# Two-layer graph attention with time encoding, batch norm, residual and layer norm

A Trainium2 kernel in Tile, and a series of changes to it. Each change is traced through the code, then its result is given.

`ordered` takes the edges in `NC` = 104 chunks of `CE` = 1024, the last one padded, and each chunk serves up to 64 nodes times 2 heads on 128 lanes in four groups of 32. For each chunk `conv` gathers feature rows by indirect DMA, encodes the edge times on VectorE and ScalarE in the first convolution, and turns features on TensorE. It then scores, weighs by `Exp`, sums with `gather_sums`, divides, and multiplies by the value weights. Rotating tiles of the `load`, `work` and `small` pools and of the PSUM pools `p_tr`, `p_s` and `p_a` carry the chunks, and semaphores derived from the tile accesses order the engines. Batch statistics of the first convolution set the scale and shift for the second, whose rows are normalised and stored to `out`.

## The inputs

The reference program's inputs, by name, type and shape:

~~~text
x: float32 [6250, 128]
src: int32 [106250]
dst: int32 [106250]
edge_attr_64: float32 [106250, 64]
edge_weight: float32 [106250]
node_vec: float32 [6250]
L0_gnn_time_w: float32 [32]
L0_gnn_time_b: float32 [32]
L0_gnn_Wq1: float32 [128, 128]
L0_gnn_bq1: float32 [128]
L0_gnn_Wk1: float32 [128, 128]
L0_gnn_bk1: float32 [128]
L0_gnn_Wv1: float32 [128, 128]
L0_gnn_bv1: float32 [128]
L0_gnn_We1: float32 [96, 128]
L0_gnn_Ws1: float32 [128, 128]
L0_gnn_bs1: float32 [128]
L0_gnn_Wq2: float32 [128, 128]
L0_gnn_bq2: float32 [128]
L0_gnn_Wk2: float32 [128, 128]
L0_gnn_bk2: float32 [128]
L0_gnn_Wv2: float32 [128, 128]
L0_gnn_bv2: float32 [128]
L0_gnn_We2: float32 [96, 128]
L0_gnn_Ws2: float32 [128, 128]
L0_gnn_bs2: float32 [128]
L0_gnn_bn_g: float32 [128]
L0_gnn_bn_b: float32 [128]
~~~

## The kernel

This version passes the check below. Parts that the changes do not touch are left out, as marked.

~~~python
from contextlib import ExitStack
import concourse.bass as bass
import concourse.tile as tile
from concourse import mybir
from concourse._compat import with_exitstack
F32 = mybir.dt.float32
I32 = mybir.dt.int32
AF = mybir.ActivationFunctionType
OP = mybir.AluOpType
AX = mybir.AxisListType
P = 128
D = 128
H = 2
C = D // H
MSG = 64
TD = 32
ED = TD + MSG
GT = 4
GE = GT * P
LOG_GE = 9
RW = MSG + 3
MASKED = -3.0e38
LOWEST = -1.0e38
EPS = 1e-5
COS = (
# ... lines 26 to 29 left out
PI_A = 6.28125
PI_B = 0.0019340515136718750
PI_C = 1.2556659146019495e-06
ROUND = 12582912.0
HALF_PI = 1.5707963267948966
T = 8
CE = T * P
NN = P // H
NQ = 4
GN = NN // NQ
GH = P // NQ
QE = CE // NQ
NC = 104
NG = NQ * NC
EW = ED + 1
BITS = 8
PAD = 1 << 13
EC = ED + 2 * BITS
FW = 1 + D + EC
APART = 2.0 ** 120
HIGHEST = 2.0 ** 119
ROOT = D ** -0.5
LN_EXP = 6
SWITCH = NC - 3
@with_exitstack
def general(ctx: ExitStack, tc: tile.TileContext, x, src, dst, edge_attr_64, edge_weight, node_vec,
            time_w, time_b, conv1, conv2, bn_g, bn_b, out):
    nc = tc.nc
    N = x.shape[0]
    E = src.shape[0]
    NB = -(-N // P)
    NP = NB * P
    NF = N // P
    NR = N - NF * P
    EP = next(p for p in range(P, 0, -1) if E % p == 0)
    EC = E // EP
    G = E // GE + NB
    const = ctx.enter_context(tc.tile_pool(name="const", bufs=1))
    dram = ctx.enter_context(tc.tile_pool(name="dram", bufs=1, space=bass.MemoryType.DRAM))
    rec_d = dram.tile([G * GE, RW], F32, name="rec_d")
    eat_d = dram.tile([G, ED, GE], F32, name="eat_d")
    kv1_d = dram.tile([NP, 2 * D + 1], F32, name="kv1_d")
    kv2_d = dram.tile([NP, 2 * D], F32, name="kv2_d")
    qt1_d = dram.tile([NP, P], F32, name="qt1_d")
    qt2_d = dram.tile([NP, P], F32, name="qt2_d")
    agg1_d = dram.tile([NP, D], F32, name="agg1_d")
    agg2_d = dram.tile([NP, D], F32, name="agg2_d")
    jp = const.tile([P, P], I32, name="jp")
    nc.gpsimd.iota(jp, pattern=[[1, P]], base=0, channel_multiplier=-1)
    ident = const.tile([P, P], F32, name="ident")
    nc.vector.tensor_scalar(ident, jp, 0.0, None, op0=OP.is_equal)
    before = const.tile([P, P], F32, name="before")
    nc.vector.tensor_scalar(before, jp, 0.0, None, op0=OP.is_gt)
    ones = const.tile([P, P], F32, name="ones")
    nc.vector.memset(ones, 1.0)
    row = const.tile([P, 1], F32, name="row")
    nc.gpsimd.iota(row, pattern=[[0, 1]], base=0, channel_multiplier=1, allow_small_or_imprecise_dtypes=True)
    row1 = const.tile([P, 1], F32, name="row1")
    nc.vector.tensor_scalar(row1, row, 1.0, None, op0=OP.add)
    def bcast(name, ap, n):
        t = const.tile([P, n], F32, name=name)
        nc.sync.dma_start(t, bass.AP(tensor=ap.tensor, offset=ap.offset, ap=[[0, P], [1, n]]))
        return t
    def column(name, ap):
        t = const.tile([P, 1], F32, name=name)
        nc.sync.dma_start(t, ap.rearrange("(p a) -> p a", a=1))
        return t
    order = ctx.enter_context(ExitStack())
    op = order.enter_context(tc.tile_pool(name="order", bufs=1))
    dsti = op.tile([EP, EC], I32, name="dsti")
    nc.sync.dma_start(dsti, dst.rearrange("(p j) -> p j", j=EC))
    srci = op.tile([EP, EC], I32, name="srci")
    nc.sync.dma_start(srci, src.rearrange("(p j) -> p j", j=EC))
    ew = op.tile([EP, EC], F32, name="ew")
    nc.sync.dma_start(ew, edge_weight.rearrange("(p j) -> p j", j=EC))
    xall = const.tile([P, NB, D], F32, name="xall")
# ... lines 106 to 109 left out
    nv = const.tile([P, NB], F32, name="nv")
# ... lines 111 to 115 left out
    for c, w in ((1, conv1), (2, conv2)):
        wq = const.tile([P, D], F32, name=f"wq{c}")
        nc.sync.dma_start(wq, w["Wq"])
        wkvs = const.tile([P, 3, D], F32, name=f"wkvs{c}")
        bkvs = const.tile([P, 3, D], F32, name=f"bkvs{c}")
# ... lines 121 to 124 left out
        we = const.tile([ED, D], F32, name=f"we{c}")
        nc.sync.dma_start(we, w["We"])
        bq = column(f"bq{c}", w["bq"])
        bqs = const.tile([P, 1], F32, name=f"bqs{c}")
# ... lines 129 to 137 left out
    zeros = op.tile([P, step], F32, name="zeros")
# ... lines 139 to 142 left out
    hi_i = op.tile([EP, EC], I32, name="hi_i")
    nc.vector.tensor_scalar(hi_i, dsti, 7, None, op0=OP.arith_shift_right)
    lo_i = op.tile([EP, EC], I32, name="lo_i")
    nc.vector.tensor_scalar(lo_i, dsti, P - 1, None, op0=OP.bitwise_and)
    hi = op.tile([EP, EC], F32, name="hi")
    nc.vector.tensor_copy(hi, hi_i)
    lo1 = op.tile([EP, EC], F32, name="lo1")
    nc.vector.tensor_scalar(lo1, lo_i, 1.0, None, op0=OP.add)
    srcf = op.tile([EP, EC], F32, name="srcf")
    nc.vector.tensor_copy(srcf, srci)
    with tc.tile_pool(name="ow", bufs=2) as ow, tc.tile_pool(name="ops", bufs=1, space=bass.MemoryType.PSUM) as ops:
        per = op.tile([EP, NB], F32, name="per")
        for b in range(NB):
            oh = ow.tile([EP, EC], F32, name="oh")
            nc.vector.tensor_scalar(oh, hi, float(b), None, op0=OP.is_equal, op1=OP.add, accum_out=per[:, b:b + 1])
        pre = ops.tile([EP, NB], F32, name="pre")
        nc.tensor.matmul(pre, before[:EP, :EP], per, start=True, stop=True)
        tot = ops.tile([P, NB], F32, name="tot")
        nc.tensor.matmul(tot, ones[:EP, :], per, start=True, stop=True)
        ng_i = op.tile([P, NB], I32, name="ng_i")
        nc.vector.tensor_scalar(ng_i, tot, float(GE - 1), None, op0=OP.add)
        ng_j = op.tile([P, NB], I32, name="ng_j")
        nc.vector.tensor_scalar(ng_j, ng_i, LOG_GE, None, op0=OP.arith_shift_right)
        ng = op.tile([P, NB], F32, name="ng")
        nc.vector.tensor_scalar(ng, ng_j, 1.0, None, op0=OP.max)
        sgi = op.tile([P, NB], F32, name="sgi")
        nc.vector.tensor_tensor_scan(sgi, ones[:, :NB], ng, 0.0, OP.mult, OP.add)
        sg = op.tile([P, NB], F32, name="sg")
        nc.vector.tensor_sub(sg, sgi, ng)
        off = op.tile([EP, NB], F32, name="off")
        nc.vector.scalar_tensor_tensor(off, sg[:EP], float(GE), pre, op0=OP.mult, op1=OP.add)
        gi = op.tile([P, G], F32, name="gi")
        nc.gpsimd.iota(gi, pattern=[[1, G]], base=0, channel_multiplier=0, allow_small_or_imprecise_dtypes=True)
        blk = op.tile([P, G], F32, name="blk")
# ... lines 177 to 179 left out
        rows = const.tile([P, G], I32, name="rows")
        nc.vector.tensor_scalar(rows, blk, float(P), row, op0=OP.mult, op1=OP.add)
        same = const.tile([P, G], F32, name="same")
        nc.vector.memset(same[:, 0:1], 0.0)
        nc.vector.tensor_tensor(same[:, 1:], blk[:, 1:], blk[:, :G - 1], OP.is_equal)
        fresh = const.tile([P, G], F32, name="fresh")
        nc.vector.tensor_scalar(fresh, same, 1.0, -LOWEST, op0=OP.subtract, op1=OP.mult)
        posf = op.tile([EP, EC], F32, name="posf")
        nc.vector.memset(posf, -1.0)
        for b in range(NB):
            oh = ow.tile([EP, EC], F32, name="oh")
            nc.vector.tensor_scalar(oh, hi, float(b), None, op0=OP.is_equal)
            run = ow.tile([EP, EC], F32, name="run")
            nc.vector.tensor_tensor_scan(run, ones[:EP, 0:1].to_broadcast([EP, EC]), oh, off[:, b:b + 1],
                                         OP.mult, OP.add)
            hit = ow.tile([EP, EC], F32, name="hit")
            nc.vector.tensor_mul(hit, run, oh)
            nc.vector.tensor_add(posf, posf, hit)
        pos = op.tile([EP, EC], I32, name="pos")
        nc.vector.tensor_copy(pos, posf)
    skip = const.tile([P, NB, D], F32, name="skip")
    def project(c, b0, n, hT, kv_d, qt_d, work, psum):
        wq, bqs, wkvs, bkvs, _ = wt[c]
        w = 2 * D + (c == 1)
        pq = psum.tile([P, GE], F32, name="pq", tag="pq")
        nc.tensor.matmul(pq[:, :n * P], wq, hT, start=True, stop=True)
        qs = work.tile([P, 4, P], F32, name="qs", tag="qs")
# ... lines 207 to 209 left out
        kv = work.tile([P, 4, w], F32, name=f"kv{c}", tag="kv")
        for i in range(n):
            pk = psum.tile([P, 3, D], F32, name="pk", tag="pk")
# ... lines 213 to 218 left out
    with tc.tile_pool(name="pw", bufs=2) as pw, tc.tile_pool(name="pps", bufs=2, space=bass.MemoryType.PSUM) as pps:
        for b0 in range(0, NB, 4):
            n = min(4, NB - b0)
            pt = pps.tile([P, GE], F32, name="pt")
            for i in range(n):
                nc.tensor.transpose(pt[:, i * P:(i + 1) * P], xall[:, b0 + i, :], ident)
            xt = pw.tile([P, GE], F32, name="xt")
# ... lines 226 to 229 left out
    with tc.tile_pool(name="rw", bufs=3) as rwp:
        for j0 in range(0, EC, ecols):
            js = slice(j0, j0 + ecols)
            r = rwp.tile([EP, ecols, RW], F32, name="r")
# ... lines 234 to 244 left out
    srcs = const.tile([P, G, GT], I32, name="srcs")
    dloc = const.tile([P, G, GT], F32, name="dloc")
    def encode(r, kv, work):
        def t3(name):
            return work.tile([P, GT, TD], F32, name=name)
        shape = [P, GT, TD]
        rel = work.tile([P, GT], F32, name="rel")
# ... lines 252 to 267 left out
    def conv(c, kv_d, qt_d, agg_d):
        we = wt[c][4]
        w = 2 * D + (c == 1)
        with ExitStack() as cs:
            load = cs.enter_context(tc.tile_pool(name=f"load{c}", bufs=3))
            work = cs.enter_context(tc.tile_pool(name=f"work{c}", bufs=3))
            state = cs.enter_context(tc.tile_pool(name=f"state{c}", bufs=2))
            p_tr = cs.enter_context(tc.tile_pool(name=f"p_tr{c}", bufs=3, space=bass.MemoryType.PSUM))
            p_s = cs.enter_context(tc.tile_pool(name=f"p_s{c}", bufs=2, space=bass.MemoryType.PSUM))
            p_pt = cs.enter_context(tc.tile_pool(name=f"p_pt{c}", bufs=2, space=bass.MemoryType.PSUM))
            p_av = cs.enter_context(tc.tile_pool(name=f"p_av{c}", bufs=1, space=bass.MemoryType.PSUM))
            m = state.tile([P, H], F32, name="m")
            nc.vector.memset(m, LOWEST)
            den = state.tile([P, H], F32, name="den")
            nc.vector.memset(den, 0.0)
            acc = state.tile([P, H, C], F32, name="acc")
            nc.vector.memset(acc, 0.0)
            def front(g):
                rowsg = rows[:, g:g + 1]
                eat = load.tile([ED, GE], F32, name="eat")
                if c == 1:
                    r = load.tile([P, GT, TD + RW], F32, name="r")
# ... lines 290 to 294 left out
                qt = load.tile([P, P], F32, name="qt")
                nc.gpsimd.indirect_dma_start(out=qt, out_offset=None, in_=qt_d,
                                             in_offset=bass.IndirectOffsetOnAxis(ap=rowsg, axis=0))
                kv = load.tile([P, GT, w], F32, name="kv")
# ... lines 299 to 301 left out
                if c == 1:
                    encode(r, kv, work)
                    pe = p_tr.tile([P, GE], F32, name="pe", tag="tr")
# ... lines 305 to 308 left out
                pf = p_tr.tile([P, GT, D], F32, name="pf", tag="tr")
                for t in range(GT):
                    nc.tensor.matmul(pf[:, t, :], eat[:, t * P:(t + 1) * P], we, start=True, stop=True)
                kve = work.tile([P, GT, 2, D], F32, name="kve")
                nc.vector.tensor_add(kve, kv[:, :, :2 * D].rearrange("p t (a d) -> p t a d", a=2),
                                     pf[:, :, None, :].to_broadcast([P, GT, 2, D]))
                pk = p_tr.tile([P, GE], F32, name="pk", tag="tr")
                for t in range(GT):
                    nc.tensor.transpose(pk[:, t * P:(t + 1) * P], kve[:, t, 0, :], ident)
                kt = work.tile([P, GE], F32, name="kt")
                nc.scalar.copy(kt, pk)
                pd = p_tr.tile([P, GE], F32, name="pd", tag="tr")
                for t in range(GT):
                    nc.tensor.transpose(pd[:, t * P:(t + 1) * P], dloc[:, g, t:t + 1].to_broadcast([P, P]), ident)
                mask = work.tile([P, GE], F32, name="mask")
                nc.vector.tensor_scalar(mask, pd, row1, MASKED, op0=OP.not_equal, op1=OP.mult)
                return qt, kve, kt, mask
            def back(g, qt, kve, kt, mask):
                nonlocal m, den, acc
                rowsg = rows[:, g:g + 1]
                s = work.tile([P, H, GE], F32, name="s")
                top = work.tile([P, H], F32, name="top")
                for h in range(H):
                    ps = p_s.tile([P, GE], F32, name="ps")
# ... lines 333 to 335 left out
                mp = work.tile([P, H], F32, name="mp")
                nc.vector.tensor_scalar(mp, m, same[:, g:g + 1], fresh[:, g:g + 1], op0=OP.mult, op1=OP.add)
                m = state.tile([P, H], F32, name="m")
                nc.vector.tensor_max(m, mp, top)
                neg = work.tile([P, H], F32, name="neg")
                nc.vector.tensor_scalar(neg, m, -1.0, None, op0=OP.mult)
                drop = work.tile([P, H], F32, name="drop")
                nc.vector.tensor_add(drop, mp, neg)
                keep = work.tile([P, H], F32, name="keep")
                nc.scalar.activation(keep, drop, AF.Exp)
                nc.vector.tensor_scalar(keep, keep, same[:, g:g + 1], None, op0=OP.mult)
                sums = work.tile([P, H], F32, name="sums")
                pv = p_av.tile([P, H, C], F32, name="pv")
                for h in range(H):
                    nc.scalar.activation(s[:, h, :], s[:, h, :], AF.Exp, bias=neg[:, h:h + 1],
                                         accum_out=sums[:, h:h + 1])
                    pp = p_pt.tile([P, GT, P], F32, name="pp")
                    for t in range(GT):
                        nc.tensor.transpose(pp[:, t, :], s[:, h, t * P:(t + 1) * P], ident)
                    pt = work.tile([P, GT, P], F32, name="pt")
# ... lines 356 to 360 left out
                den = state.tile([P, H], F32, name="den")
# ... lines 362 to 364 left out
                acc = state.tile([P, H, C], F32, name="acc")
                nc.vector.tensor_mul(acc, old, keep[:, :, None].to_broadcast([P, H, C]))
                nc.vector.tensor_add(acc, acc, pv)
                inv = work.tile([P, H], F32, name="inv")
                nc.vector.tensor_scalar(inv, den, 1e-30, None, op0=OP.max)
                nc.vector.reciprocal(inv, inv)
                res = work.tile([P, D], F32, name="res")
# ... lines 372 to 380 left out
    with ExitStack() as bs:
        one = bs.enter_context(tc.tile_pool(name="bn1", bufs=1))
        pw = bs.enter_context(tc.tile_pool(name="bnw", bufs=2))
        pps = bs.enter_context(tc.tile_pool(name="bnp", bufs=2, space=bass.MemoryType.PSUM))
        hT = one.tile([P, NP], F32, name="hT")
        for b0 in range(0, NB, 4):
            n = min(4, NB - b0)
            a = pw.tile([P, 4, D], F32, name="a")
            nc.sync.dma_start(a[:, :n], agg1_d[b0 * P:(b0 + n) * P, :].rearrange("(b p) d -> p b d", p=P))
            nc.vector.tensor_add(a[:, :n], a[:, :n], skip[:, b0:b0 + n])
            pt = pps.tile([P, GE], F32, name="pt")
# ... lines 392 to 394 left out
        mu = one.tile([P, 1], F32, name="mu")
# ... lines 396 to 398 left out
        sq = one.tile([P, N], F32, name="sq")
        var = one.tile([P, 1], F32, name="var")
        nc.scalar.activation(sq, hT[:, :N], AF.Square, accum_out=var)
        nc.vector.tensor_scalar(var, var, 1.0 / N, EPS, op0=OP.mult, op1=OP.add)
        std = one.tile([P, 1], F32, name="std")
        nc.scalar.activation(std, var, AF.Sqrt)
        scale = one.tile([P, 1], F32, name="scale")
# ... lines 406 to 413 left out
    with tc.tile_pool(name="ln", bufs=2) as ln:
        nb = 7
        for b0 in range(0, NB, nb):
            n = min(nb, NB - b0)
            shape = [P, n, D]
            y = ln.tile([P, nb, D], F32, name="y")[:, :n]
# ... lines 420 to 422 left out
            mean = ln.tile([P, nb], F32, name="mean")[:, :n]
# ... lines 424 to 426 left out
            sq = ln.tile([P, nb, D], F32, name="sq")[:, :n]
            nc.scalar.activation(sq, y, AF.Square)
            var = ln.tile([P, nb], F32, name="var")[:, :n]
# ... lines 430 to 441 left out
def load_features(nc, pl, x, node_vec):
    N = x.shape[0]
    NF = N // P
    NR = N - NF * P
    rows = pl.rows = pl.hT[:, :NF * (1 + D)].rearrange("p (b d) -> p b d", d=1 + D)
    pl.cuts = list(zip(range(0, NF, 12), [*range(12, NF, 12), NF]))
    nc.sync.dma_start(pl.times, node_vec[:NF * P].rearrange("(p b) -> p b", b=NF))
    for i, (b0, b1) in enumerate(pl.cuts):
        nc.sync.dma_start(rows[:, b0:b1, 1:], x[:NF * P, :].rearrange("(p b) d -> p b d", b=NF)[:, b0:b1])
        if i == 0:
            nc.sync.dma_start(pl.rest[:NR, 1:], x[NF * P:N, :])
            nc.sync.dma_start(pl.rest[:NR, 0:1], node_vec[NF * P:N].rearrange("(p a) -> p a", a=1))
def pass_features(nc, pl, dram, N):
    NF = pl.rows.shape[1]
    pl.xv_d = dram.tile([N, 1 + D], F32, name="xv_d")
    to = pl.xv_d[:NF * P, :].rearrange("(p b) d -> p b d", b=NF)
    for i, (b0, b1) in enumerate(pl.cuts):
        nc.vector.tensor_copy(pl.rows[:, b0:b1, 0], pl.times[:, b0:b1])
        nc.sync.dma_start(to[:, b0:b1], pl.rows[:, b0:b1])
        if i == 0:
            nc.sync.dma_start(pl.xv_d[NF * P:N, :], pl.rest[:N - NF * P])
        yield
def room(nc, pl, const, c, w, brief=None):
    wq, wk = ((brief or const).tile([P, D], F32, name=f"{name}{c}") for name in ("fwq", "fwk"))
    web, ws = (const.tile([P, D], F32, name=f"{name}{c}") for name in ("fwe", "fws"))
    bq, bk = (const.tile([P, 1], F32, name=f"{name}{c}") for name in ("fbq", "fbk"))
    nc.gpsimd.memset(web[ED:], 0.0)
    pl.raw[c] = (wq, wk, web, bq, bk)
    pl.web[c] = web
    pl.ws[c] = ws
    return ((wq, w["Wq"]), (wk, w["Wk"]), (web[:ED], w["We"]), (bq, w["bq"].rearrange("(p a) -> p a", a=1)),
            (bk, w["bk"].rearrange("(p a) -> p a", a=1)), (web[ED:EW], w["bv"].rearrange("(a d) -> a d", a=1)),
            (ws, w["Ws"]))
def load_column(eng, const, name, ap):
    t = const.tile([P, 1], F32, name=name)
    eng.dma_start(t, ap.rearrange("(p a) -> p a", a=1))
    return t
def broadcast(nc, const, name, ap, n):
    t = const.tile([P, n], F32, name=name)
    nc.sync.dma_start(t, bass.AP(tensor=ap.tensor, offset=ap.offset, ap=[[0, P], [1, n]]))
    return t
def load_others(nc, pl, const, conv2, bn_g, bn_b):
    for i, (to, ap) in enumerate(pl.later):
        nc.sync.dma_start(to, ap)
        if i % 2:
            yield
    pl.bs2 = broadcast(nc, const, "fbs2", conv2["bs"], D)
    yield
    pl.bng = load_column(nc.sync, const, "fbng", bn_g)
    pl.bnb = load_column(nc.sync, const, "fbnb", bn_b)
    yield
def matrices(nc, pl, c, const, bank, brief=None):
    wq, wk, web, bq, bk = pl.raw[c]
    turned = []
    for i, w in enumerate((wq, wk, web)):
        pt = bank()
        nc.tensor.transpose(pt, w, pl.ident)
        t = (brief or const).tile([P, P], F32, name=f"ftr{c}{i}")
# ... lines 500 to 508 left out
    for i, kt in enumerate((wkt, wett)):
        for h in range(H):
# ... lines 511 to 513 left out
            a = const.tile([P, P], F32, name=f"fm{c}{h}{i}")
# ... lines 515 to 517 left out
            b = const.tile([P, 1], F32, name=f"fb{c}{h}{i}")
# ... lines 519 to 523 left out
def codes(nc, pl, const, mw, bank):
    cn = mw.tile([P, P], F32, name="fcn")
    nc.vector.memset(cn, 0.0)
    bits = mw.tile([P, BITS], I32, name="fnbits")
    nc.vector.tensor_tensor(bits, pl.lanes.to_broadcast([P, BITS]), pl.bitm, OP.bitwise_and)
    nc.vector.tensor_scalar(cn[:, ED:ED + BITS], bits, 0.0, APART, op0=OP.not_equal, op1=OP.mult)
    nc.vector.tensor_scalar(cn[:, ED + BITS:EC], bits, 0.0, APART, op0=OP.is_equal, op1=OP.mult)
    pt = bank()
    nc.tensor.transpose(pt, cn, pl.ident)
    pl.code = const.tile([P, P], F32, name="fcode")
    nc.vector.tensor_copy(pl.code, pt)
def tables(nc, pl, c, fT, b0, work, bank):
    o = work.tile([P, GE, H, 2], F32, name="fo", tag="fo", bufs=1)
    for i, (a, b) in enumerate(pl.mats[c]):
        pg = bank()
        pl.step = nc.tensor.matmul(pg, a, fT, start=True, stop=True)
        if i == 2 * H:
            skip = work.tile([P, GE], F32, name="fskip", tag="fskip", bufs=1)
# ... lines 542 to 552 left out
def turn_features(nc, pl, mp, N):
    xT = pl.xT
    NF = pl.rows.shape[1]
    nc.vector.memset(xT[:, N:], 0.0)
    lanes = xT[:, :NF * P].rearrange("d (p b) -> d b p", b=NF)
    for b0 in range(0, NF, 4):
        n = min(4, NF - b0)
        px = mp.tile([P, 4, P], F32, name="fpx")
# ... lines 561 to 564 left out
    if N > NF * P:
        px = mp.tile([P, 4, P], F32, name="fpx")
# ... lines 567 to 569 left out
def ordered(ctx: ExitStack, tc: tile.TileContext, pl, x, dst, edge_attr_64, conv2, bn_g, bn_b, out):
    nc = tc.nc
    N = x.shape[0]
    E = dst.shape[0]
    NP = pl.NP
    hT = pl.hT
    ident, wv, web, tw, tb = pl.ident, pl.wv, pl.web, pl.tw, pl.tb
    const = ctx.enter_context(tc.tile_pool(name="fconst", bufs=1))
    dram = ctx.enter_context(tc.tile_pool(name="fdram", bufs=1, space=bass.MemoryType.DRAM))
    h_d = dram.tile([N + NN, D], F32, name="h_d")
    hn_d = dram.tile([N, D], F32, name="hn_d")
    at_round = [0]
    stats = const.tile([P, -(-N // GE), 6], F32, name="fstats")
    res_d = dram.tile([NP, D], F32, name="res_d")
    ea_d = dram.tile([NC, P, T * EC], F32, name="ea_d")
    et_d = dram.tile([NC, EC, CE], F32, name="et_d")
    xT = pl.xT = const.tile([P, NP], F32, name="fxT")
    def bounds(j):
        return max(0, N - GN * (NG - j)), min(N - GN if j % NQ else N - NN, GN * j)
    def window(k, g):
        if k == NC - 1:
            return range(2 * g - 3, 2 * g + 1)
        return range(max(2 * g - 1, 0 if k == 0 else -1), 2 * g + 2 + (k == g == 0))
    whole = (E - (NC - 1) * CE) // P
    qpi = const.tile([P, 1], F32, name="qpi")
    nc.vector.memset(qpi, HALF_PI)
    eps = const.tile([NN, 1], F32, name="feps")
    nc.vector.memset(eps, EPS)
    place_of = pl.place_of
    target = const.tile([P, NC], F32, name="ftarget")
    def targets():
        lane = const.tile([P, NQ], F32, name="flane")
        nc.vector.tensor_copy(lane[:, 0:1], pl.lanes)
        nc.vector.memset(lane[:, 1:2], 0.0)
        for i in range(1, NQ):
            nc.vector.tensor_scalar(lane[:, 2:3], lane[:, 0:1], GH * i - 0.5, -float(GH), op0=OP.is_gt, op1=OP.mult)
            nc.vector.tensor_add(lane[:, 1:2], lane[:, 1:2], lane[:, 2:3])
        nc.vector.tensor_add(lane[:, 3:4], lane[:, 0:1], lane[:, 1:2])
        own = lane[:, 3:4]
        nbq = pl.nbf[:, :NG].rearrange("a (c i) -> a c i", i=NQ)
        away = const.tile([1, 2, NQ, NC], F32, name="faway")
        for i in range(NQ):
            nc.vector.tensor_sub(away[:, 0, i], nbq[:, :, i], nbq[:, :, 0])
        nc.vector.tensor_sub(away[:, 1].rearrange("a i c -> a c i"), pl.nbf[:, 1:].rearrange("a (c i) -> a c i", i=NQ), nbq)
        pg = pl.bank().rearrange("p (i c) -> p i c", c=P)
        for i in range(2):
            for q in range(NQ):
                nc.tensor.matmul(pg[q * GH:(q + 1) * GH, i, :NC], pl.ones[0:1, :GH], away[:, i, q], start=True, stop=True)
        none = const.tile([P, NC], F32, name="fnone")
        nc.vector.tensor_scalar(none, pg[:, 1, :NC], float(H), own, op0=OP.mult, op1=OP.is_le)
        nc.vector.tensor_scalar(target, pg[:, 0, :NC], float(H), own, op0=OP.mult, op1=OP.add)
        nc.vector.scalar_tensor_tensor(target, none, float(P), target, op0=OP.mult, op1=OP.add)
    AHEAD = 4
    SINGLE, LATE = 43, 85
    def encoded(j):
        return j - 3 if SINGLE <= j < LATE else j - 2
    RAW = 6
    hidden = list(range(-(-N // GE)))
    def conv(c, extra, first_blocks=None):
        cs = ExitStack()
        load = cs.enter_context(tc.tile_pool(name=f"fload{c}", bufs=6 if c else AHEAD + 3))
        work = cs.enter_context(tc.tile_pool(name=f"fwork{c}", bufs=2))
        small = cs.enter_context(tc.tile_pool(name=f"fsmall{c}", bufs=3))
        p_tr = cs.enter_context(tc.tile_pool(name=f"fp_tr{c}", bufs=4, space=bass.MemoryType.PSUM))
        p_s = cs.enter_context(tc.tile_pool(name=f"fp_s{c}", bufs=2, space=bass.MemoryType.PSUM))
        p_a = cs.enter_context(tc.tile_pool(name=f"fp_a{c}", bufs=2, space=bass.MemoryType.PSUM))
        pl.bank = lambda: p_tr.tile([P, GE], F32, name="fpg", tag="tr")
        together = mybir.DependencyInfo(mybir.DependencyClass.Sync, mybir.DependencyReason.DATA)
        ets = [pl.xT[:EC, i * CE:(i + 1) * CE] for i in range(AHEAD + 2)]
        ch = {}
        outgoing = []
        def send(n=1):
            for _ in range(min(n, len(outgoing))):
                to, rows = outgoing.pop(0)
                nc.sync.dma_start(to, rows)
        groups = [slice(g * GH, (g + 1) * GH) for g in range(NQ)]
        done = []
        def fetch(k):
# ... lines 648 to 656 left out
            s.f = load.tile([P, T * FW], F32, name="ff")
# ... lines 658 to 671 left out
            s.tab = load.tile([P, NN * H, 2], F32, name="ftab")
            for g, r in enumerate(groups):
                nc.sync.dma_start(s.tab[:, r], pl.tab_d[c][:, bass.ds(s.nb[g], GN)].rearrange("p n h w -> p (n h) w"))
            if c == 0:
                s.skip = load.tile([P, NN], F32, name="fsk", bufs=AHEAD + 4)
                nc.sync.dma_start(s.skip, pl.skip_d[:, bass.ds(s.nb[0], NN)])
            if c:
                s.et = ets[k % len(ets)]
                nc.sync.dma_start(s.et, et_d[k])
                s.r = load.tile([NN, D], F32, name="fr", bufs=7)
                nc.sync.dma_start(s.r, res_d[bass.ds(s.nb[0], NN), :])
                send()
        def mark(k):
            e = ch[k].e
            bits = small.tile([P, T, BITS], I32, name="fbits")
            nc.vector.tensor_tensor(bits, pl.dsts[:, :, k:k + 1].to_broadcast([P, T, BITS]),
                                    pl.bitm[:, None, :].to_broadcast([P, T, BITS]), OP.bitwise_and)
            nc.vector.tensor_scalar(e[:, :, ED:ED + BITS], bits, 0.0, None, op0=OP.is_equal)
            nc.vector.tensor_scalar(e[:, :, ED + BITS:], bits, float(NN), None, op0=OP.min)
        def gather(k, rows, behind=None):
            f = ch[k].x
            for t in rows:
                if k == NC - 1 and t > whole:
                    continue
                row = nc.gpsimd.indirect_dma_start(
                    out=f[:, t, :D + 1 - c], out_offset=None, in_=(h_d[:N, :] if k < RAW else hn_d) if c else pl.xv_d,
                    in_offset=bass.IndirectOffsetOnAxis(ap=pl.srcs[:, t, k:k + 1], axis=0))
                if behind is not None:
                    tc.add_manual_dep(row.ins, behind.ins.name, together, reason="the row gathers of a chunk keep TensorE's pace")
                    behind = None
        shape = [P, T, TD]
        def lead(k):
            return 3 if c else AHEAD
        def yield_first(bring):
            if not c:
                bring(range(T))
                return
            bring(range(5))
            bring(range(5, T), pl.step)
            first_blocks()
        def hide(n):
            step = None
            for b0 in hidden[:n]:
                step = put_rows(hn_d, b0, *turned_rows(b0, small.tile([P, GE // P, P], F32, name="fhn", bufs=4)))
            del hidden[:n]
            return step
        args, turned = [], []
        def encode(k):
            s = ch[k]
            if not args:
                args.append(work.tile([P, 2, T, TD], F32, name="farg"))
            arg = args[0][:, len(args) - 1]
            args.append(k)
            rel = work.tile([P, T], F32, name="frel")
            turn = work.tile(shape, F32, name="fturns")
            nc.vector.tensor_sub(rel, s.x[:, :, 0], pl.ew[:, :, k])
            nc.vector.tensor_mul(arg, rel[:, :, None].to_broadcast(shape), tw[:, None, :].to_broadcast(shape))
            nc.vector.tensor_add(arg, arg, tb[:, None, :].to_broadcast(shape))
            nc.vector.tensor_scalar(turn, arg, INV_2PI, 0.25, op0=OP.mult, op1=OP.add)
            nc.vector.tensor_scalar(turn, turn, ROUND, ROUND, op0=OP.add, op1=OP.subtract)
            for part in (PI_A, PI_B, PI_C):
                nc.vector.scalar_tensor_tensor(arg, turn, -part, arg, op0=OP.mult, op1=OP.add)
            nc.vector.tensor_scalar(arg, arg, -3 * HALF_PI, HALF_PI, op0=OP.max, op1=OP.min)
        def sine():
            arg, *of = args
            args.clear()
            for i, k in enumerate(of):
                nc.scalar.activation(ch[k].e[:, :, :TD], arg[:, i], AF.Sin, bias=qpi)
            turned.extend(of)
        def place():
            for k in turned:
                nc.sync.dma_start(ea_d[k], ch[k].f[:, :T * EC])
            turned.clear()
        def turn_in(k, u):
            s = ch[k]
            if u == 0:
                s.ft = work.tile([P, CE], F32, name="fft")
                if c == 0:
                    s.et = work.tile([EC, CE], F32, name="fet")
            px = p_tr.tile([P, GE], F32, name="fpx", tag="tr")
            for t in range(4):
                last = nc.tensor.transpose(px[:, t * P:(t + 1) * P], s.x[:, u * 4 + t, 1 - c:1 - c + D], ident)
            if c and k < RAW:
                nc.scalar.activation(s.ft[:, u * GE:(u + 1) * GE], px, AF.Relu, bias=pl.shift, scale=pl.scale)
            else:
                nc.scalar.copy(s.ft[:, u * GE:(u + 1) * GE], px)
            if c:
                return last
            pe = p_tr.tile([P, GE], F32, name="fpe", tag="tr")
            for t in range(4):
                last = nc.tensor.transpose(pe[:EC, t * P:(t + 1) * P], s.e[:, u * 4 + t], ident)
            nc.scalar.copy(s.et[:, u * GE:(u + 1) * GE], pe[:EC])
            if u:
                nc.sync.dma_start(et_d[k], s.et)
            return last
        def score(k):
            s = ch[k]
            n = len(window(k, 0)) * P
            s.ps = p_s.tile([P, GE], F32, name="fps")[:, :n]
            todo = []
            for g, r in enumerate(groups):
                tiles, at = window(k, g), 0
                for own in (False, True):
                    part = [t for t in tiles if (t >= 0) == own]
                    for i in range(2 if part else 0):
                        todo.append((at, g, r, s if own else s.behind, i, tiles.index(part[0]) * P, part[0] % T * P, len(part) * P))
                        at += len(part) * P
            steps = []
            for _, _, r, of, i, to, at, n in sorted(todo, key=lambda one: one[:2]):
                kd = EC if i else D
                steps.append(nc.tensor.matmul(s.ps[r, to:to + n], s.tab[:kd, r, i], (of.et if i else of.ft)[:kd, at:at + n],
                                              start=i == 0, stop=i == 1))
            half, step = steps[NQ - 1], steps[-1]
            return half, step
        def lowest(k):
            s = ch[k]
            low = small.tile([P, 1], F32, name="flow")
            nc.vector.tensor_reduce(low, s.ps, AX.X, OP.min)
            s.bias = small.tile([P, 1], F32, name="fm")
            nc.vector.tensor_scalar(s.bias, low, HIGHEST, None, op0=OP.min)
        def weigh(k):
            s = ch[k]
            s.s = work.tile([P, GE], F32, name="fs")
            nc.scalar.activation(s.s[:, :s.ps.shape[1]], s.ps, AF.Exp, bias=s.bias, scale=-1.0)
        def turn_weights(k):
            s = ch[k]
            s.pt = work.tile([P, GE], F32, name="fpt")
            n = len(window(k, 0))
            pp = p_tr.tile([P, GE], F32, name="fppt", tag="tr")
            for t in range(n):
                last = nc.tensor.transpose(pp[:, t * P:(t + 1) * P], s.s[:, t * P:(t + 1) * P], ident)
            nc.scalar.copy(s.pt[:, :n * P], pp[:, :n * P])
            return last
        def gather_sums(k):
            s = ch[k]
            bank = p_a.tile([P, 2, 2 * P], F32, name="fpa")
            s.pa = bank[:, 0]
            s.po = bank[:, 1].rearrange("p (i n) -> p i n", i=2)
            tiles = [window(k, g) for g in range(NQ)]
            n = len(tiles[0])
            steps = []
            for t in range(n):
                for g, r in enumerate(groups):
                    i = tiles[g][t]
                    f = (s if i >= 0 else s.behind).f
                    at = i % T * EC
                    both = bass.AP(tensor=f.tensor, offset=f.offset + at,
                                   ap=[f.ap[0], [T * EC + i % T * (1 + D) + 1 - c - at, 2], [1, D]])
                    steps.append(nc.tensor.matmul(s.pa[r].rearrange("p (a d) -> p a d", a=2),
                                                  s.pt[:, t * P + g * GH:t * P + (g + 1) * GH], both,
                                                  start=t == 0, stop=t == n - 1))
            return steps[3], steps[7], steps[-1]
        def divide(k):
            s = ch[k]
            inv = small.tile([P, 1], F32, name="finv")
            nc.vector.tensor_scalar(inv, s.pa[:, ED:EW], 1e-30, None, op0=OP.max)
            nc.vector.reciprocal(inv, inv)
            s.a = small.tile([P, 2 * P], F32, name="fa", bufs=2)
            nc.vector.tensor_scalar(s.a, s.pa, inv, None, op0=OP.mult)
            s.sel = small.tile([P, P], F32, name="fsel", bufs=2)
            nc.vector.tensor_scalar(s.sel, place_of, target[:, k:k + 1], None, op0=OP.is_equal)
        def normalise(k):
            rows = ch[k].x[:, :, :D]
            for i, op in enumerate((OP.mult, OP.add)):
                nc.vector.tensor_tensor(rows, rows, pl.spread[:, None, i].to_broadcast([P, T, D]), op)
            nc.vector.tensor_scalar(rows, rows, 0.0, None, op0=OP.max)
        def finish_turn(k):
            s = ch[k]
            nc.tensor.matmul(s.po[:, 0], s.a[:, P:], s.sel, start=True, stop=True)
            step = nc.tensor.matmul(s.po[:, 1], s.a[:, :P], s.sel, start=True, stop=True)
            s.at = small.tile([P, 2, P], F32, name="fat", bufs=2)
            nc.vector.tensor_copy(s.at, s.po)
            return step
        def product(k):
            po, at = ch[k].po, ch[k].at
            if c == 0:
                nc.tensor.matmul(po[:, 0], wv[c], at[:, 0], start=True, stop=False)
                nc.tensor.matmul(po[:, 0], web[c], at[:, 1], start=False, stop=True)
                return
            at = at.rearrange("p i (n h) -> p i n h", h=H)
            for h in range(H):
                r = slice(h * C, (h + 1) * C)
                nc.tensor.matmul(po[:NN, 0, r], at[:, 0, :, h], wv[c][:, r], start=True, stop=False)
                nc.tensor.matmul(po[:NN, 0, r], at[:, 1, :, h], web[c][:, r], start=False, stop=True)
        def finish(k):
            product(k)
            complete(k)
        def complete(k):
            s = ch.pop(k)
            po = s.po
            if c == 0:
                res = small.tile([P, NN], F32, name="fres")
# ... lines 864 to 873 left out
                if k == NC - 1:
                    pr = pl.bank()[:NN, :P]
                    nc.tensor.transpose(pr, res, ident)
                    rows = small.tile([NN, P], F32, name="fhl", bufs=1)
# ... lines 878 to 880 left out
            res = small.tile([NN, D], F32, name="fres")
            mean = small.tile([NN, 1], F32, name="fmean")
            nc.vector.scalar_tensor_tensor(res, po[:NN, 0], 1.0, s.r, op0=OP.mult, op1=OP.add, accum_out=mean)
            nc.vector.tensor_scalar(mean, mean, -1.0 / D, None, op0=OP.mult)
            off = small.tile([NN, 1], F32, name="foff")
            nc.vector.tensor_scalar(off, mean, ROOT, None, op0=OP.mult)
            var = small.tile([NN, 1], F32, name="fvar")
            sq = small.tile([NN, D], F32, name="fsq")
            nc.scalar.activation(sq, res, AF.Square, bias=off, scale=ROOT, accum_out=var)
            done.append((k, s.nb[0], res, mean, var))
        def store(j, at, res, mean, var):
            nc.scalar.activation(var, var, AF.Ln, bias=eps)
            nc.scalar.activation(var, var, AF.Exp, scale=-0.5)
            o = small.tile([NN, D], F32, name="fout", bufs=6)
            nc.vector.tensor_scalar(o, res, mean, var, op0=OP.add, op1=OP.mult)
            if j == NC - 1:
                outgoing.append((out[N - NN:N, :], o))
                return
            outgoing.append((out[bass.ds(at, NN), :], o))
        def pull(gen, n):
            for _ in range(n):
                next(gen, None)
        with cs, tc.manual_schedule():
            ended = None
            for k in range(-lead(-NC), NC - 2 if c else NC + 3):
                def on(j):
                    return 0 <= j < NC
                coming = [j for j in range(k + lead(k - 1), k + lead(k) + 1) if on(j)]
                filling = c and k == -1
                def bring(rows, behind=None):
                    for j in coming:
                        gather(j, rows, behind)
# ... lines 913 to 990 left out
                def put():
                    while done:
                        store(*done.pop(0))
                    send(len(outgoing))
# ... lines 995 to 1029 left out
    NT = NP // GE
    with tc.tile_pool(name="fpw", bufs=2) as pw:
        with tc.tile_pool(name="ftp", bufs=3, space=bass.MemoryType.PSUM) as mp, tc.manual_schedule():
            turn_features(nc, pl, mp, N)
        def pass_rows(b0):
            r0 = b0 * GE
            n = min(GE, N - r0)
            rows = turned_rows(b0)
            nc.vector.bn_stats(stats[:, b0], hT[:, r0:r0 + n])
            yield
            put_rows(h_d, b0, *rows)
            yield
        def turned_rows(b0, rows=None):
            r0 = b0 * GE
            n = -(-min(GE, N - r0) // P)
            pt = pl.bank().rearrange("p (b d) -> p b d", d=P)
            for i in range(n):
                step = nc.tensor.transpose(pt[:, i], hT[:, r0 + i * P:r0 + (i + 1) * P], ident)
            if rows is None:
                rows = pw.tile([P, GE // P, P], F32, name="fhr", bufs=2)
            nc.vector.tensor_copy(rows[:, :n], pt[:, :n])
            return rows, step
        def put_rows(to, b0, rows, step):
            r0 = b0 * GE
            n = min(GE, N - r0)
            full = n // P
            if full:
                nc.sync.dma_start(to[r0:r0 + full * P, :].rearrange("(b p) d -> p b d", p=P), rows[:, :full])
            left = n - full * P
            for a, b in ((0, left // 16 * 16), (left // 16 * 16, left)):
                if a < b:
                    nc.sync.dma_start(to[r0 + full * P + a:r0 + full * P + b, :], rows[a:b, full])
            return step
        def rest():
            def second():
                yield from load_others(nc, pl, const, conv2, bn_g, bn_b)
                yield from matrices(nc, pl, 1, const, lambda: pl.bank()[:, :P])
# ... lines 1067 to 1091 left out
        moments = const.tile([P, 2], F32, name="fmom")
        nc.vector.bn_aggr(moments, stats)
        std = const.tile([P, 1], F32, name="fstd")
        nc.vector.tensor_scalar(std, moments[:, 1:], EPS, None, op0=OP.add)
        nc.scalar.activation(std, std, AF.Sqrt)
        scale = pl.scale = const.tile([P, 1], F32, name="fscale")
        nc.vector.reciprocal(scale, std)
        nc.vector.tensor_mul(scale, scale, pl.bng)
        shift = pl.shift = const.tile([P, 1], F32, name="fshift")
        nc.vector.tensor_mul(shift, scale, moments[:, 0:1])
        nc.vector.tensor_sub(shift, pl.bnb, shift)
        def residual(b0):
            r0 = b0 * GE
            xr = pw.tile([P, 4, D], F32, name="fxr")
# ... lines 1106 to 1119 left out
        def block(b0):
            res = residual(b0)
            next(res)
            yield from tables(nc, pl, 1, hT[:, b0 * GE:(b0 + 1) * GE], b0, pw, lambda: pl.bank())
            next(res, None)
            yield
        def relu(b0):
            r = slice(b0 * GE, (b0 + 1) * GE)
            nc.scalar.activation(hT[:, r], hT[:, r], AF.Relu, bias=shift, scale=scale)
        def first_blocks():
            for b0 in range(1, NT):
                relu(b0)
            nc.scalar.add_instruction(mybir.InstLoadActFuncSet(name=nc.get_next_instruction_name(), ins=[], outs=[],
                                                               act_func_set_id=LN_EXP))
        with tc.tile_pool(name="fpp2", bufs=3, space=bass.MemoryType.PSUM) as pp, tc.manual_schedule():
            pl.bank = lambda: pp.tile([P, GE], F32, name="fpg")
# ... lines 1136 to 1138 left out
            diag = const.tile([P, 2, P], F32, name="fdiag")
            spread = pl.spread = const.tile([P, 2, P], F32, name="fspread")
            pb = pp.tile([P, 2, P], F32, name="fpb", bufs=1)
# ... lines 1142 to 1145 left out
        def rest():
            for b0 in range(1, NT):
                yield from block(b0)
                yield
                yield
        conv(1, rest(), first_blocks)
@with_exitstack
def tile_gnn_resnorm(ctx: ExitStack, tc: tile.TileContext, x, src, dst, edge_attr_64, edge_weight, node_vec,
                     time_w, time_b, conv1, conv2, bn_g, bn_b, out):
    nc = tc.nc
    N = x.shape[0]
    E = src.shape[0]
    keep = ctx.enter_context(tc.tile_pool(name="keep", bufs=1))
    made = ctx.enter_context(tc.tile_pool(name="made", bufs=1, space=bass.MemoryType.DRAM))
    nbs = keep.tile([1, NG], I32, name="nbs")
    oki = keep.tile([1, 1], I32, name="oki")
    got = Plan()
    with tc.tile_pool(name="plan", bufs=1) as pl, tc.tile_pool(name="planw", bufs=2) as mw, \
            tc.tile_pool(name="planp", bufs=2, space=bass.MemoryType.PSUM) as pp, tc.manual_schedule():
        left = E - (NC - 1) * CE
        NP = got.NP = -(-(N + NN) // GE) * GE
        got.hT = keep.tile([P, NP], F32, name="fhT")
        nc.gpsimd.memset(got.hT[:, N // P * (1 + D):], 0.0)
        got.rest = keep.tile([P, 1 + D], F32, name="fxrest")
        nc.gpsimd.memset(got.rest[96:], 0.0)
        got.times = keep.tile([P, N // P], F32, name="fnv")
        got.raw, got.web, got.ws, got.mats = {}, {}, {}, ([], [])
        got.tab_d = [made.tile([P, NP, H, 2], F32, name=f"tab{c}_d") for c in (0, 1)]
        got.skip_d = made.tile([P, NP], F32, name="skip_d")
        drows = pl.tile([NC, CE + 1], I32, name="drows")
        nc.gpsimd.memset(drows[96:, left:], PAD)
        srows = pl.tile([NC, CE], I32, name="srows")
        nc.gpsimd.memset(srows[96:, left:], 0)
        erows = pl.tile([NC, CE], F32, name="erows")
        nc.gpsimd.memset(erows[96:, left:], 0.0)
        def rows(eng, to, flat, n, parts=((0, 96), (96, NC - 1)), end=None):
            for r0, r1 in parts:
                eng.dma_start(to[r0:r1], bass.AP(tensor=flat.tensor, offset=flat.offset + r0 * CE, ap=[[CE, r1 - r0], [1, n]]))
            if end or end is None and len(parts) > 1:
                eng.dma_start(to[NC - 1:, :left], flat[(NC - 1) * CE:].rearrange("(a e) -> a e", a=1))
# ... lines 1186 to 1189 left out
        tail = pl.tile([1, 2, NQ], I32, name="tail")
# ... lines 1191 to 1197 left out
        got.wv = [keep.tile([P, D], F32, name=f"fwv{c}") for c in (0, 1)]
        got.later = [*room(nc, got, keep, 1, conv2), (got.wv[1], conv2["Wv"])]
        jpp = pl.tile([P, P], I32, name="fjp")
        nc.gpsimd.iota(jpp, pattern=[[1, P]], base=0, channel_multiplier=-1)
        lane_i = keep.tile([P, 1], I32, name="lane_i")
        nc.gpsimd.iota(lane_i, pattern=[[0, 1]], base=0, channel_multiplier=1)
        bitm = got.bitm = keep.tile([P, BITS], I32, name="fbitm")
# ... lines 1205 to 1208 left out
        got.place_of = keep.tile([P, P], F32, name="fplace")
        nc.gpsimd.iota(got.place_of, pattern=[[1, P]], base=0, channel_multiplier=0, allow_small_or_imprecise_dtypes=True)
        ident = got.ident = keep.tile([P, P], F32, name="fident")
        nc.vector.tensor_scalar(ident, jpp, 0.0, None, op0=OP.is_equal)
        ones = got.ones = keep.tile([P, P], F32, name="pones")
        nc.vector.memset(ones, 1.0)
        most = pl.tile([1, NG], F32, name="most")
        nc.vector.memset(most, float(GN))
        def bank():
            return pp.tile([P, P], F32, name="fpt")
        def wide():
            return pp.tile([P, GE], F32, name="fpx")
        srcs = got.srcs = keep.tile([P, T, NC], I32, name="fsrcs")
        ew = got.ew = keep.tile([P, T, NC], F32, name="few")
        dsts = got.dsts = keep.tile([P, T, NC], I32, name="fdsts")
        def columns(t, to):
            if t.dtype != F32:
                f = mw.tile([NC, CE], F32, name="rowf")
                nc.vector.tensor_copy(f, t[:, :CE])
                t = f
            for t0 in range(0, T, 4):
                pt = pp.tile([P, 4, NC], F32, name="fpx")
                for i in range(4):
                    nc.tensor.transpose(pt[:, i], t[:, (t0 + i) * P:(t0 + i + 1) * P], ident[:NC, :NC])
                nc.vector.tensor_copy(to[:, t0:t0 + 4], pt)
        columns(srows, srcs)
        passed = pass_features(nc, got, made, N)
        picked = pl.tile([NC, 2 * NQ], F32, name="picked")
# ... lines 1237 to 1240 left out
        px = pp.tile([1, NQ, P], F32, name="ppick", bufs=1)
        py = pp.tile([1, NQ, P], F32, name="ppick2", bufs=1)
# ... lines 1243 to 1246 left out
        starts = pl.tile([1, NC + 1, NQ], F32, name="starts")
        nc.vector.memset(starts[:, NC:], float(N))
        nc.vector.tensor_copy(starts[:, :NC], px[:, :, :NC].rearrange("a i c -> a c i"))
        prior = pl.tile([1, NC, NQ], F32, name="prior")
# ... lines 1251 to 1255 left out
        nbf = got.nbf = keep.tile([1, NG + 1], F32, name="nbf")
# ... lines 1257 to 1263 left out
        edge = pl.tile([1, 9], F32, name="edge")
# ... lines 1265 to 1268 left out
        ends = pl.tile([1, 2, NQ], F32, name="ends")
# ... lines 1270 to 1282 left out
        down = pl.tile([NC, CE], F32, name="down")
        nc.vector.tensor_tensor(down, drows[:, 1:], drows[:, :CE], OP.is_lt)
        worst = pl.tile([NC, 1], F32, name="worst")
# ... lines 1286 to 1288 left out
        pb = pp.tile([1, 1], F32, name="pb", tag="one", bufs=1)
        nc.tensor.matmul(pb, worst, ones[:NC, 0:1], start=True, stop=True)
        wrong = pl.tile([1, 1], F32, name="wrong")
        nc.vector.tensor_copy(wrong, pb)
        x0 = pl.tile([P, GE // P, D], F32, name="fx0")
        nc.scalar.dma_start(x0, x[:GE, :].rearrange("(b p) d -> p b d", p=P))
        rows(nc.scalar, erows, edge_weight, CE)
        tot = pl.tile([1, 1], F32, name="tot")
# ... lines 1297 to 1306 left out
        xT0 = pl.tile([P, GE], F32, name="fxT0")
# ... lines 1308 to 1320 left out
_PRE = "L0_gnn_"
_WEIGHTS = [m + n for n in ("q", "k", "v", "e", "s") for m in "Wb" if m + n != "be"]
def launch_program(arrays):
# ... lines 1324 to 1327 left out
    for name, a in arrays.items():
        a = np.ascontiguousarray(a)
        given[f"in_{name}"] = a
        args[name] = nc.dram_tensor(f"in_{name}", a.shape, mybir.dt.from_np(a.dtype), kind="ExternalInput").ap()
    out = nc.dram_tensor("out_0", arrays["x"].shape, F32, kind="ExternalOutput").ap()
# ... lines 1333 to 1338 left out
def kernel(**inputs):
    from concourse.bass_utils import run_bass_kernel_spmd as run
    nc, given = launch_program(inputs)
    return run(nc, [given], core_ids=[0]).results[0]["out_0"]
~~~

## The check

Each version is built for the chip and then run in the instruction-level simulator with its race detector on. The run must end, and the outputs must be finite and agree with the reference within bounds. A version can fail by a data race (a PSUM bank conflict among them), a semaphore race, a deadlock, NaN or inf, wrong values, a read of memory that it has not written, or a refusal by the build. The simulator fills memory that was never written with NaN and refuses most reads of bytes that still belong to an earlier tile. Tile gives a tile its slot at its first write; tiles of one tag take their slots in the order in which the code first writes them, while other ready work may be reordered; a deadlock over slots is found when the kernel is built.

## Change 1, to the kernel above

~~~diff
--- before.py
+++ after.py
@@ -598,7 +598,8 @@
     place_of = pl.place_of
     target = const.tile([P, NC], F32, name="ftarget")
     def targets():
-        lane = const.tile([P, NQ], F32, name="flane")
+        aside = pw.tile([P, GE // P, P], F32, name="fhr", bufs=2)
+        none, spare, lane = aside[:, 0, :NC], aside[:, 1, :NC], aside[:, 2, :NQ]
         nc.vector.tensor_copy(lane[:, 0:1], pl.lanes)
         nc.vector.memset(lane[:, 1:2], 0.0)
         for i in range(1, NQ):
~~~

In `targets`, `lane` becomes a slice of a tile named `fhr` from the pool `pw`, beside two further slices called `none` and `spare`, instead of a tile of its own in `const`. Two things are to be checked: whether `pw` is bound and open wherever `targets` is called, and whether the two `fhr` slots can rotate between `targets` and `turned_rows` with every read of `lane` done before its slot is reused.

`pw` is bound in `ordered` by `with tc.tile_pool(name="fpw", bufs=2) as pw:`. `targets` fills `target`, which `divide` reads, and splits a bank from `pl.bank()`, which `conv` sets to a `[P, GE]` tile. The first convolution's banks also serve `pass_rows`, whose `stats` are read by `bn_aggr` before `fpp2` opens, and `turned_rows` beneath it draws `fhr` from the same `pw`. The pool is therefore open through the first convolution, where `targets` works.

`targets` has no `yield`. The tile's first write is `nc.vector.tensor_copy(lane[:, 0:1], pl.lanes)`, and its last read, through `own`, is the `tensor_scalar` that writes `target`. `pass_rows` turns results of the first convolution, which have passed `divide` and so `target`, so `aside` is the first `fhr` tile and finds a free slot of two. A later `turned_rows` copy into that slot waits for a release that depends on reads already issued. Only the four columns of `lane` are read, each after its write; `none` is rebound to `fnone`, and `spare` is only named.

Verdict: it passes the check.

Result: the version passed the check.

## Change 2, to the kernel above

~~~diff
--- before.py
+++ after.py
@@ -837,8 +837,8 @@
             nc.vector.tensor_scalar(rows, rows, 0.0, None, op0=OP.max)
         def finish_turn(k):
             s = ch[k]
-            nc.tensor.matmul(s.po[:, 0], s.a[:, P:], s.sel, start=True, stop=True)
-            step = nc.tensor.matmul(s.po[:, 1], s.a[:, :P], s.sel, start=True, stop=True)
+            nc.tensor.transpose(s.po[:, 0], s.a[:, P:], s.sel)
+            step = nc.tensor.transpose(s.po[:, 1], s.a[:, :P], s.sel)
             s.at = small.tile([P, 2, P], F32, name="fat", bufs=2)
             nc.vector.tensor_copy(s.at, s.po)
             return step
~~~

The two matmuls in `finish_turn` that multiply the halves of `s.a` by `s.sel` become TensorE transposes with `s.sel` passed as the identity. Two things are to be checked: whether `s.sel` has exactly one 1 in every row and column for each chunk, given how `targets` fills `target`, and whether `divide` has finished reading `s.pa` before the transposes write `s.po` in the same bank.

`s.sel` compares `place_of`, whose rows hold 0 to 127, with one `target` per lane. A lane marked in `none` has 128 added and matches no column, so its row is zero. The other lanes have `own` below twice the gap to the next group's start, so group q's columns end where the next group's begin. A column thus has one 1 or none, and the matrix need not be a permutation. The Trainium skill's page "TensorE: Matmul & The Clock Gate" gives a transpose as `in.T @ identity`, the very product the two matmuls formed. A column with a 1 takes that lane of `s.a`; an empty one takes 0.

`fpa` is `[P, 2, 2 * P]`, 512 fp32 or one bank, with `s.pa` in the first half and `s.po` in the second. `divide` last reads `s.pa` in the `tensor_scalar` that writes `s.a`. Both transposes read `s.a`, so TensorE waits for that instruction, and its PSUM read is over before `s.po` is written.

Verdict: it passes the check.

Result: the version passed the check.

## Change 3, to the kernel above

~~~diff
--- before.py
+++ after.py
@@ -694,7 +694,7 @@
                 if k == NC - 1 and t > whole:
                     continue
                 row = nc.gpsimd.indirect_dma_start(
-                    out=f[:, t, :D + 1 - c], out_offset=None, in_=(h_d[:N, :] if k < RAW else hn_d) if c else pl.xv_d,
+                    out=f[:, t, (1 if c else 0):1 + D], out_offset=None, in_=(h_d[:N, :] if k < RAW else hn_d) if c else pl.xv_d,
                     in_offset=bass.IndirectOffsetOnAxis(ap=pl.srcs[:, t, k:k + 1], axis=0))
                 if behind is not None:
                     tc.add_manual_dep(row.ins, behind.ins.name, together, reason="the row gathers of a chunk keep TensorE's pace")
@@ -750,7 +750,7 @@
                     s.et = work.tile([EC, CE], F32, name="fet")
             px = p_tr.tile([P, GE], F32, name="fpx", tag="tr")
             for t in range(4):
-                last = nc.tensor.transpose(px[:, t * P:(t + 1) * P], s.x[:, u * 4 + t, 1 - c:1 - c + D], ident)
+                last = nc.tensor.transpose(px[:, t * P:(t + 1) * P], s.x[:, u * 4 + t, 1:], ident)
             if c and k < RAW:
                 nc.scalar.activation(s.ft[:, u * GE:(u + 1) * GE], px, AF.Relu, bias=pl.shift, scale=pl.scale)
             else:
@@ -816,7 +816,7 @@
                     f = (s if i >= 0 else s.behind).f
                     at = i % T * EC
                     both = bass.AP(tensor=f.tensor, offset=f.offset + at,
-                                   ap=[f.ap[0], [T * EC + i % T * (1 + D) + 1 - c - at, 2], [1, D]])
+                                   ap=[f.ap[0], [T * EC + i % T * (1 + D) + 1 - at, 2], [1, D]])
                     steps.append(nc.tensor.matmul(s.pa[r].rearrange("p (a d) -> p a d", a=2),
                                                   s.pt[:, t * P + g * GH:t * P + (g + 1) * GH], both,
                                                   start=t == 0, stop=t == n - 1))
@@ -831,7 +831,7 @@
             s.sel = small.tile([P, P], F32, name="fsel", bufs=2)
             nc.vector.tensor_scalar(s.sel, place_of, target[:, k:k + 1], None, op0=OP.is_equal)
         def normalise(k):
-            rows = ch[k].x[:, :, :D]
+            rows = ch[k].x[:, :, 1:]
             for i, op in enumerate((OP.mult, OP.add)):
                 nc.vector.tensor_tensor(rows, rows, pl.spread[:, None, i].to_broadcast([P, T, D]), op)
             nc.vector.tensor_scalar(rows, rows, 0.0, None, op0=OP.max)
~~~

In the second convolution the gathered feature rows move from column 0 to column 1 of `s.x`, and the transposes, `both` and `normalise` read them there. Two things are to be checked: whether every access to these rows uses the same offset, and whether every element of `s.f` that `both` covers, including those after the last tile's `EC` columns, is written in that convolution.

The gather writes `f[:, t, 1:1 + D]`, `turn_in` and `normalise` take `1:`, and the second block of `both` begins at `T * EC + i % T * (1 + D) + 1`. In the second convolution all four name columns 1 to 128 of a 129-wide row, and in the first the offset was 1 already. The accesses agree.

The first block of `both` starts at `i % T * EC` and is `D` = 128 long, while `EC` = 96 + 16 = 112. For tile 7 it covers elements 784 to 911 of `s.f`; the codes end at `T * EC` = 896, so it runs over the first 16 columns of feature row 0. The codes kept in `ea_d` fill elements 0 to 895, and the gather for t = 0 starts at 897. Element 896 still belongs to an earlier `ff` tile.

In chunk 0, group 3 has tiles 5, 6 and 7, so `gather_sums` makes the refused read. On a chip the old finite number would reach only column 112 of `s.pa`, which meets a zero row of `web`; only the simulator's rule is broken.

Verdict: it reads memory that it has not written, or goes out of bounds.

Result: the version read memory that it had not written, or went out of bounds.

~~~text
RuntimeError: Attempt to read data for sbuf tensor ff_18347 (id: 1991) accessed memory that's potentially conflicting with
  - ff_16862 (line 657, id: 1807)
~~~
